# A change to a kernel

A Trainium2 kernel in raw Bass. Each change is traced through the code before it is run; then its result is given, and at the end why.

## The inputs

From the reference program:

~~~python
kernel_name = 'mk_prb_d1_jaxref_r8_3470d4'
~~~

The reference program's inputs, by name, type and shape:

~~~text
L0_attn_inputs: float32 [4, 1024, 128]
L0_attn_Wq: float32 [128, 128]
L0_attn_bq: float32 [128]
L0_attn_Wk: float32 [128, 128]
L0_attn_bk: float32 [128]
L0_attn_Wv: float32 [128, 128]
L0_attn_bv: float32 [128]
L0_attn_Wo: float32 [128, 128]
L0_attn_bo: float32 [128]
L0_ffn_w_gate: float32 [352, 128]
L0_ffn_w_up: float32 [352, 128]
L0_ffn_w_down: float32 [128, 352]
~~~

## The kernel

This version passes the check below. Parts that the changes do not touch are left out, as marked.

~~~python
from contextlib import ExitStack
import concourse.bass as bass
from concourse import mybir
F32 = mybir.dt.float32
BF16 = mybir.dt.bfloat16
I32 = mybir.dt.int32
ALU = mybir.AluOpType
ACT = mybir.ActivationFunctionType
AX = mybir.AxisListType
P = 128
B, S, E = 4, 1024, 128
H = 16
D = E // H
I = 352
NT = B * S // P
GT = 4
NG = B * S // (GT * P)
GW = GT * P
QUADS = H // 4
KT = S // P
HALF = S // 2
UNITS = 2 * KT
NU = B * QUADS * UNITS
BLK = 16
IC = [(0, 128), (128, 128), (256, I - 256)]
LN_EPS = 1e-5
LN_TILES = [slice(0, KT), slice(KT, NT)]
SCALE = float(D) ** -0.5
SLOPES = [2.0 ** (-8.0 * (h + 1) / H) for h in range(H)]
ROUND = 1.5 * 2.0 ** 22
EXP_BITS = 0x7F800000
TWO_ONES = 1 + (0x3F80 / 2 ** 23)
Q_PART = [0, 0, 0, 1, 1, 2]
K_PART = [0, 1, 2, 0, 1, 0]
C = len(Q_PART)
HROWS = D * C
ROW_BIAS = HROWS
ROW_MAX = ROW_BIAS + 3
ROW_END = ROW_MAX + 2
XROWS = P // 2
assert len(K_PART) == C and ROW_END <= XROWS
W_GATE, W_UP, W_DOWN = 0, 3 * P, 6 * P
W_END = 6 * P + I
PW = 2 * P
JOB_0 = W_END + 2 * PW
PI = 2 * I
NP = NT // 2
QKV_IN = 16 * 6
W_IN = 16 * 7
X_LOADS = 4
PARTS_IN = 16 * 6
GATHERED = 16 * 4
BIAS_IN = 16 * 2
MAX_IN = 16 * 2
LEAD = 22
CHUNKS = 2 * B * QUADS * UNITS
HALVES = 2 * B * QUADS
FFN_FIRST, FFN_LAST = 6, 229
AT_END = ("turn", "pvT")
IN_DVE_RING = ("pvT", "bvo")
def turn_unit(m):
    return (16 * m + 15 - LEAD) // 2 + 1
def chunk(pos):
    m, c = divmod(pos, 16)
    n, half = divmod(m, 2)
    x, g, qt = c % 2, c // 8, c // 2 % 4
    return m, n // QUADS, n % QUADS, half, x, g, qt
def unit_of(U):
    n, u = divmod(U, UNITS)
    return n // QUADS, n % QUADS, u // KT, u % KT
HEAD = tuple((x, g) for x in ((LEAD + 1) % 2, LEAD % 2) for g in range(2))
LAST = (CHUNKS - LEAD) // 2
RINGED = LAST + 1
TAIL_BANKS = 5
def head(U, j):
    return HEAD[j] if U < LAST else HEAD[2 * (j % 2) + j // 2]
FROM_XT = {("gate", 0): 1, ("gate", 1): 3, ("up", 0): 10, ("up", 1): 11, ("hT", 0): 21, ("hT", 1): 27,
           ("down", 0): 28, ("down", 1): 29}
ROUNDED = 13
def norm_unit(b):
    return 1 if b == 1 else 60 * b - 59
def parts_unit(g):
    return 60 * (g // 2 - 1) + 16 + 15 * (g % 2)
def plan():
    at, busy = {}, set()
    def put(first, *job):
        place = job[0] in AT_END
        while (first, place) in busy:
            first += 1
        busy.add((first, place))
        at[job] = first
        return first
    for U, job in enumerate(("bvo", "gT", "uT", "dT")):
        put(U, job)
    for m in range(HALVES):
        if m >= LEAD // 16:
            put(turn_unit(m), "turn", m)
        put(KT * (m + 1) + (2 if m + 1 < HALVES else 1), "pvT", m)
    for p in range(NP):
        start = FFN_FIRST + (FFN_LAST - FFN_FIRST) * p // (NP - 1)
        U = put(start, "xT", p)
        for kind in ("gate", "up", "hT", "down"):
            if kind == "hT":
                U += ROUNDED - 1
            for t in range(2):
                U = put(max(U + 1, start + FROM_XT[kind, t]), kind, p, t)
    for b in range(1, B):
        for g in (2 * b, 2 * b + 1):
            U = norm_unit(b) + 1 + 4 * (g % 2)
            for name in ("xnT", "q", "k"):
                U = put(U + 1, name, g)
            assert U < parts_unit(g)
            put(max(U, QUADS * UNITS * (b - 1) + 2) + 1, "v", g)
    U = 0
    for hb in range(2 * B):
        U = put(max(U, at["pvT", hb // 2 * 8 + 6 + hb % 2], at["down", 2 * hb + 1, 1] - 1) + 1, "ctxT", hb)
        for i in range(2):
            U = put(max(U, at["down", 2 * hb + 1, 1]) + 1 + i, "wo", hb, i)
    return at
AT = plan()
JOBS = {}
for _job, _unit in AT.items():
    JOBS.setdefault(_unit, []).append(_job)
def middle(U):
    return [job for job in JOBS.get(U, ()) if job[0] not in AT_END]
def end(U):
    return [job for job in JOBS.get(U, ()) if job[0] in AT_END]
def rings():
    act, dve = {}, {}
    def to_act(*key):
        act[key] = len(act)
    def to_dve(*key):
        dve[key] = len(dve)
    for g in range(2):
        for name in ("xnT", "q", "k", "v"):
            to_act(name, g)
    for pos in range(LEAD):
        to_dve("max", pos)
        if pos == 17:
            to_act("turn", 0)
    def to_ring(job):
        (to_dve if job[0] in IN_DVE_RING else to_act)(*job)
    for U in range(NU + 2 * KT):
        for i in range(2):
            if LEAD + 2 * U + i < CHUNKS:
                to_dve("max", LEAD + 2 * U + i)
            for j in (2 * i, 2 * i + 1):
                if U < NU:
                    to_act("exp", U, j)
            for job in middle(U) if i == 0 else ():
                to_ring(job)
        for job in end(U):
            to_ring(job)
    return act, dve
ST, MX = rings()
def attn_ffn(nc, x, wq, bq, wk, bk, wv, bv, wo, bo, wg, wu, wd, out):
    with ExitStack() as ctx:
        def sb(name, shape, dt):
            return ctx.enter_context(nc.sbuf_tensor(name, shape, dt))
        def psum(name, shape, dt):
            return ctx.enter_context(nc.psum_tensor(name, shape, dt))
        def sem(name):
            return ctx.enter_context(nc.semaphore(name))
# ... lines 164 to 191 left out
        q_rows = nc.dram_tensor("q_rows", [P, C, B * S], BF16, kind="Internal").ap()
        k_rows = nc.dram_tensor("k_rows", [P, C, B * S], BF16, kind="Internal").ap()
        bias_rows = nc.dram_tensor("bias_rows", [H, 3, S], BF16, kind="Internal").ap()
        m_rows = [nc.dram_tensor(f"m_rows{i}", [2, 2, 2, 4, P], BF16, kind="Internal").ap() for i in range(2)]
# ... lines 196 to 210 left out
        hid = sb("hid", [P, PI], F32)
        down_s = sb("down_s", [P, PW], F32)
        hq = sb("hq", [P, 2, 3 * P], F32)
        hqT = [sb(f"hqT{i}", [P, 3 * P], F32) for i in range(2)]
        zb = sb("zb", [P, JOB_0], F32)
        mb = sb("mb", [P, JOB_0], F32)
        am, scn, inv, sc = (sb(n, [P, JOB_0 // BLK], F32) for n in ("am", "scn", "inv", "sc"))
        dist, bias_f = probs[1][0:H, 0:2, :], probs[1][0:H, 2:4, :]
        dist, bias_f = (a.rearrange("h t s -> h (t s)") for a in (dist, bias_f))
        bias_p = probs[2][0:H, 0:3, :].rearrange("h t s -> h (t s)").bitcast(BF16).rearrange("h (c s) -> h c s", c=3)
        qkv_in = sem("qkv_in")
        w_in = sem("w_in")
        x_in = [sem(f"x_in{i}") for i in range(X_LOADS)]
        ident_ok = sem("ident_ok")
        ident_b_ok = sem("ident_b_ok")
        dist_ok = sem("dist_ok")
        pad_ok = sem("pad_ok")
        ones_ok = sem("ones_ok")
        v_zero_ok = sem("v_zero_ok")
        pool_step = sem("pool_step")
        dve_step = sem("dve_step")
        bias_ok = sem("bias_ok")
        bias_out = sem("bias_out")
        bias_in = [sem(f"bias_in{i}") for i in range(QUADS)]
        var_ok = sem("var_ok")
        std_ok = sem("std_ok")
        bqs_ok = sem("bqs_ok")
        ln_ok = sem("ln_ok")
        xn_ok = sem("xn_ok")
        two_parts_ok = sem("two_parts_ok")
        parts_ok = sem("parts_ok")
        parts_out = [sem(f"parts_out{i}") for i in range(2)]
        gathered = [sem(f"gathered{i}") for i in range(QUADS)]
        parts_max_ok = sem("parts_max_ok")
        m_out = [sem(f"m_out{i}") for i in range(2)]
        m_in = [sem(f"m_in{i}") for i in range(2)]
        st_full = sem("st_full")
        st_free = sem("st_free")
        mx_full = sem("mx_full")
        mx_free = sem("mx_free")
        pv_done = sem("pv_done")
        pv_kept = sem("pv_kept")
        bv_ok = sem("bv_ok")
        bo_ok = sem("bo_ok")
        xb_ok = sem("xb_ok")
        max_abs_ok = sem("max_abs_ok")
        inv_ok = sem("inv_ok")
        hid_ok = sem("hid_ok")
        down_ok = sem("down_ok")
        out_ok = sem("out_ok")
        z_ok = sem("z_ok")
        pow_ok = sem("pow_ok")
        quant_ok = sem("quant_ok")
        stored = [sem(f"stored{i}") for i in range(2)]
        x_tok = x.rearrange("b (t p) e -> (b t) p e", p=P)
        out_tok = out.rearrange("b (t p) e -> (b t) p e", p=P)
        block = ctx.enter_context(nc.Block())
        def blocks(ap):
            return ap.rearrange("p (n k) -> p n k", k=BLK)
        def spread(ap):
            return ap.unsqueeze(2).to_broadcast([ap.shape[0], ap.shape[1], BLK])
        tail = ST["exp", RINGED, 0]
        pvT_slot = MX["pvT", HALVES - 2] % 2
        def bank(*key):
            n = ST[key]
            if n >= tail and (n - tail) % TAIL_BANKS < 2:
                return mx[1 - pvT_slot][:, 512 * ((n - tail) % TAIL_BANKS):][:, 0:512]
            i = (n if n < tail else tail + (n - tail) % TAIL_BANKS - 2) % 3
            return low[:, 512 * i:512 * i + 512]
        def slot(*key):
            return mx[pvT_slot if key == ("pvT", HALVES - 1) else MX[key] % 2]
        def pair_x(p):
            return xn_s[p // 4 % 2][:, p % 4 * PW:(p % 4 + 1) * PW]
        def head_rows(x, end):
            return slice(XROWS * x, XROWS * x + end)
        def job_cols(job):
            return JOB_0 if job == 0 else PI + (PW if job + 1 < NP else 0)
        def x_cols(job):
            first = W_END if job == 0 else PI
            return [(first + i * PW, p) for i, p in enumerate((0, 1) if job == 0 else (job + 1,)) if p < NP]
        @block.sync
        def _(sp):
            for i in range(2):
                sp.sem_inc(stored[i], 16)
            q_flat = q_rows.rearrange("r c s -> (r c) s")
            k_flat = k_rows.rearrange("r c s -> (r c) s")
            def x_load(g):
                sp.dma_start(x_s[:, g * GW:(g + 1) * GW].rearrange("p (t e) -> p t e", e=E),
                             x_tok[g * GT:(g + 1) * GT].rearrange("t p e -> p t e")).then_inc(
                                 x_in[g * X_LOADS // NG], 16)
            for g in range(2):
                x_load(g)
            for dst, src in ((wq_s, wq), (wk_s, wk), (wv_s, wv)):
                sp.dma_start(dst[:], src).then_inc(qkv_in, 16)
            for dst, src in ((bq_s, bq), (bk_s, bk), (bv_s, bv)):
                sp.dma_start(dst[:], src.rearrange("(p a) -> p a", a=1)).then_inc(qkv_in, 16)
            for g in range(2, NG):
                x_load(g)
            for base, w in ((W_GATE, wg), (W_UP, wu)):
                sp.dma_start(w_all[:, base:base + 2 * P].rearrange("p (c k) -> p c k", k=P),
                             w[0:2 * P, :].rearrange("(c p) k -> p c k", p=P)).then_inc(w_in, 16)
                sp.dma_start(w_all[0:IC[2][1], base + 2 * P:base + 3 * P], w[2 * P:I, :]).then_inc(w_in, 16)
            sp.dma_start(w_all[:, W_DOWN:W_DOWN + I], wd).then_inc(w_in, 16)
            sp.dma_start(wo_s[:], wo).then_inc(w_in, 16)
            sp.dma_start(bo_s[:], bo.rearrange("(a e) -> a e", a=1).to_broadcast([P, E])).then_inc(w_in, 16)
            def part_rows(part):
                return slice(*((0, 3), (3, 5), (5, 6))[part])
            def q_part(g, part):
                to = q_rows[:, part_rows(part), g * GW:(g + 1) * GW]
                sp.dma_start(to, qk_p[g % 2][0][:, part:part + 1, :].to_broadcast([P, to.shape[1], GW])).then_inc(
                    parts_out[g % 2], 16)
            def k_parts(g, part):
                to = k_rows[:, part_rows(part), g * GW:(g + 1) * GW]
                sp.dma_start(to, qk_p[g % 2][1][:, 0:to.shape[1], :]).then_inc(parts_out[g % 2], 16)
            def parts_to_dram(g):
                sp.wait_ge(two_parts_ok, g + 1)
                q_part(g, 0)
                q_part(g, 1)
                k_parts(g, 1)
                k_parts(g, 2)
                sp.wait_ge(parts_ok, g + 1)
                q_part(g, 2)
                k_parts(g, 0)
            def gather(b, quad):
                r0, col = 32 * quad * C, b * S
                if b:
                    sp.wait_ge(st_free, ST["exp", ((b - 1) * QUADS + quad + 1) * UNITS - 1, 3] + 1)
                for i in range(2):
                    sp.wait_ge(parts_out[i], (b + 1) * PARTS_IN)
                for to, rows in ((q_op, q_flat), (k_op, k_flat)):
                    for x in range(2):
                        sp.dma_start(to[quad][XROWS * x:XROWS * x + HROWS, :, :],
                                     rows[r0:r0 + 4 * HROWS, col:col + S].rearrange(
                                         "(g x r) s -> x r g s", g=2, x=2)[x]).then_inc(gathered[quad], 16)
            def bias_rows_in(quad):
                for x in range(2):
                    sp.dma_start(k_op[quad][XROWS * x + ROW_BIAS:XROWS * x + ROW_MAX, :, :],
                                 bias_rows[4 * quad:4 * quad + 4].rearrange("(g x) c s -> x c g s", x=2)[x]).then_inc(
                                     bias_in[quad], 16)
            def max_rows(m):
                i, quad, half = m % 2, m // 2 % QUADS, m % 2
                sp.wait_ge(st_free, ST["turn", m] + 1)
                if m >= 2:
                    sp.wait_ge(m_in[i], m // 2 * MAX_IN)
                sp.dma_start(m_rows[i].rearrange("c x g t q -> (c x g t) q"), max_t[i][:]).then_inc(m_out[i], 16)
                sp.wait_ge(m_out[i], (m // 2 + 1) * 16)
                for part in range(2):
                    sp.dma_start(q_op[quad][ROW_MAX + part:P:XROWS, :, half * HALF:(half + 1) * HALF],
                                 m_rows[i][part].rearrange("x g t q -> x g (t q)")).then_inc(m_in[i], 16)
            def store(g, t0, t1):
                i = g % 2
                sp.wait_ge(out_ok, 2 * g + t1 * 2 // GT)
                sp.dma_start(out_tok[g * GT + t0:g * GT + t1].rearrange("t p e -> p t e"),
                             o_s[i][:, t0 * P:t1 * P].rearrange("p (t e) -> p t e", e=E)).then_inc(stored[i], 16)
            sp.wait_ge(bias_ok, 1)
            sp.dma_start(bias_rows, bias_p).then_inc(bias_out, 16)
            sp.wait_ge(ones_ok, 1)
            sp.wait_ge(bias_out, 16)
            for quad in range(QUADS):
                bias_rows_in(quad)
            for g in range(2):
                parts_to_dram(g)
            for quad in range(QUADS):
                gather(0, quad)
            max_rows(0)
            for U in range(NU + 2 * KT):
                for job in JOBS.get(U - 1, ()):
                    if job[0] == "turn":
                        max_rows(job[1])
                for g in range(2, NG):
                    if parts_unit(g) + 6 == U:
                        parts_to_dram(g)
                for b in range(1, B):
                    for quad in range(QUADS):
                        if max(parts_unit(2 * b + 1) + 7, (b - 1) * QUADS * UNITS + (quad + 1) * UNITS + 1) == U:
                            gather(b, quad)
                for job in JOBS.get(U - 3, ()):
                    if job[0] == "wo" and job[2] == 1:
                        if job[1] + 1 < NG:
                            store(job[1], 0, GT)
            for t in (0, GT // 2):
                store(NG - 1, t, t + GT // 2)
            for i in range(2):
                sp.wait_ge(stored[i], 16 + 16 * NG // 2 + 16 * i)
        @block.gpsimd
        def _(pool):
            steps = [0]
            def mark(ins):
                steps[0] += 1
                ins.then_inc(pool_step, 1)
            def settle():
                pool.wait_ge(pool_step, steps[0])
            def link(ins):
                mark(ins)
                settle()
            link(nc.gpsimd.memset(ident[:], 0.0))
            nc.gpsimd.affine_select(out=ident[:], in_=ident[:], compare_op=ALU.not_equal, fill=1.0, base=0,
                                    pattern=[[-1, P]], channel_multiplier=1).then_inc(ident_ok, 1)
            link(nc.gpsimd.memset(slope[:], 0.0))
            for h in range(H):
                link(nc.gpsimd.affine_select(out=slope[:], in_=slope[:], compare_op=ALU.not_equal, fill=SLOPES[h],
                                             base=-h, pattern=[[0, 1]], channel_multiplier=1))
# ... lines 413 to 421 left out
            def last_parts(g):
                i = g % 2
                pool.wait_ge(two_parts_ok, g + 1)
                nc.gpsimd.tensor_tensor(qk_p[i][0][:, 2, :], qk_r[i][0], qk_p[i][0][:, 1, :], ALU.subtract)
                nc.gpsimd.tensor_tensor(qk_p[i][1][:, 2, :], qk_r[i][1], qk_p[i][1][:, 1, :],
                                        ALU.subtract).then_inc(parts_ok, 1)
# ... lines 428 to 431 left out
            pool.wait_ge(ident_ok, 1)
            nc.gpsimd.tensor_scalar(bv_w[:], ident[:], 0.0, bv_s[:, 0:1], ALU.mult, ALU.add).then_inc(bv_ok, 1)
            def scale_to_grid(job):
                pool.wait_ge(inv_ok, job + 1)
                w, values = (W_END, w_all) if job == 0 else (PI, hid)
                mark(nc.gpsimd.tensor_tensor(blocks(zb[:, 0:w]), blocks(values[:]), spread(inv[:, 0:w // BLK]), ALU.mult))
                for c, p in x_cols(job):
                    mark(nc.gpsimd.tensor_tensor(blocks(zb[:, c:c + PW]), blocks(pair_x(p)),
                                                 spread(inv[:, c // BLK:(c + PW) // BLK]), ALU.mult))
                settle()
                pool.sem_inc(z_ok, 1)
            def add_power(job):
                w = job_cols(job)
                z, m = zb[:, 0:w], mb[:, 0:w]
                pool.wait_ge(pow_ok, job + 1)
                link(nc.gpsimd.tensor_scalar(m, m, 1.0, ROUND, ALU.max, ALU.mult))
                link(nc.gpsimd.tensor_tensor(z, z, m, ALU.add))
            def take_power(job):
                w = job_cols(job)
                z, m = zb[:, 0:w], mb[:, 0:w]
                link(nc.gpsimd.tensor_tensor(z, z, m, ALU.subtract))
            def scale_back(job):
                if job == 0:
                    mark(nc.gpsimd.tensor_tensor(blocks(w_all[:]), blocks(zb[:, 0:W_END]), spread(sc[:, 0:W_END // BLK]),
                                                 ALU.mult))
                else:
                    n = PI // BLK
                    if job >= 2:
                        pool.wait_ge(st_full, ST["hT", job - 2, 1] + 1)
                    mark(nc.gpsimd.tensor_tensor(
                        hq[:, :, 0:I].rearrange("p t (n k) -> p t n k", k=BLK),
# ... lines 463 to 472 left out
            def add_bias(b):
                pool.wait_ge(bo_ok, 1)
                for i in range(2):
                    group = x_s[:, b * S + i * GW:b * S + (i + 1) * GW].rearrange("p (t e) -> p t e", e=E)
                    ins = nc.gpsimd.tensor_tensor(group, group, bo_s[:].unsqueeze(1).to_broadcast([P, GT, E]), ALU.add)
                ins.then_inc(xb_ok, 1)
            def normalize(g):
                b, i = g // 2, g % 2
                pool.wait_ge(ln_ok, 2)
                for t in range(GT):
                    c = (i * GT + t) * P
                    ins = nc.gpsimd.tensor_scalar(xn_s[b % 2][:, c:c + P], x_s[:, b * S + c:b * S + c + P],
                                                  rstd[:, g * GT + t:g * GT + t + 1], nmr[:, g * GT + t:g * GT + t + 1],
                                                  ALU.mult, ALU.add)
                ins.then_inc(xn_ok, 1)
            def three_parts(g, j, name):
# ... lines 489 to 500 left out
            def swish(p):
                pool.wait_ge(st_free, ST["gate", p, 1] + 1)
                link(nc.gpsimd.tensor_scalar(tanh_s[:], tanh_s[:], 1.0, None, ALU.add))
                link(nc.gpsimd.tensor_tensor(gate_s[:], tanh_s[:], gate_s[:], ALU.mult))
            def hidden(p, t):
                half = slice(t * I, (t + 1) * I)
                pool.wait_ge(st_free, ST["up", p, t] + 1)
                link(nc.gpsimd.tensor_tensor(hid[:, half], gate_s[:, half], up_s[:, half], ALU.mult))
                pool.sem_inc(hid_ok, 1)
            def add_down(p, t):
                to = x_s[:, p * PW + t * P:p * PW + (t + 1) * P]
                pool.wait_ge(st_free, ST["down", p, t] + 1)
                pool.wait_ge(xb_ok, p // 4 + 1)
                link(nc.gpsimd.tensor_tensor(to, to, down_s[:, t * P:(t + 1) * P], ALU.add))
                pool.sem_inc(down_ok, 1)
            def add_wo(hb, i):
                to = o_s[hb % 2][:, i * PW:(i + 1) * PW]
                pool.wait_ge(st_free, ST["wo", hb, i] + 1)
                nc.gpsimd.tensor_tensor(to, to, x_s[:, hb * GW + i * PW:hb * GW + (i + 1) * PW], ALU.add).then_inc(out_ok, 1)
            def max_parts(m):
                pool.wait_ge(mx_free, MX["max", 16 * m + 15] + 1)
                if m >= 2:
                    pool.wait_ge(st_full, ST["turn", m - 2] + 1)
                link(nc.gpsimd.tensor_copy(neg_parts[m % 2][:, 0:16], neg_max[m % 2][:]))
                link(nc.gpsimd.tensor_tensor(neg_parts[m % 2][:, 16:32], neg_max[m % 2][:], neg_parts[m % 2][:, 0:16],
                                             ALU.subtract))
                pool.sem_inc(parts_max_ok, 1)
# ... lines 528 to 533 left out
            for U in range(NU + 2 * KT):
# ... lines 535 to 540 left out
                for job in JOBS.get(U - 1, ()):
                    if job[0] == "gate" and job[2] == 1:
                        swish(job[1])
                    elif job[0] == "up":
                        hidden(job[1], job[2])
                    elif job[0] == "down":
                        add_down(job[1], job[2])
                    elif job[0] == "wo" and job[1] + 1 < NG:
                        add_wo(job[1], job[2])
                for p in range(NP):
                    up = AT["up", p, 1]
                    if U == up + 5:
                        scale_to_grid(p + 1)
                    if U == up + 7:
                        add_power(p + 1)
                    if U == up + 9:
                        take_power(p + 1)
                    if U == up + 10:
                        scale_back(p + 1)
                for g in range(2, NG):
                    if U == norm_unit(g // 2):
                        normalize(g)
# ... lines 563 to 567 left out
        def _(act):
            def std(part):
                act.wait_ge(var_ok, part + 1)
                ln_part = ln[:, :, LN_TILES[part]]
                nc.scalar.activation(ln_part[:, 1, :], ln_part[:, 0, :], ACT.Sqrt).then_inc(std_ok, 1)
            def full(*key):
                act.wait_ge(st_full, ST[key] + 1)
            def normalize(g):
                for t in range(GT):
                    ins = nc.scalar.activation(xn_s[0][:, (g * GT + t) * P:(g * GT + t + 1) * P],
                                               x_s[:, (g * GT + t) * P:(g * GT + t + 1) * P], ACT.Identity,
                                               scale=rstd[:, g * GT + t:g * GT + t + 1],
                                               bias=nmr[:, g * GT + t:g * GT + t + 1])
                ins.then_inc(xn_ok, 1)
            def keep_xnT(g):
                full("xnT", g)
                if g >= 2:
                    act.wait_ge(st_full, ST["v", g - 2] + 1)
                nc.scalar.copy(xnT_s[g % 2][:], bank("xnT", g)).then_inc(st_free, 1)
            def keep_q(g):
                full("q", g)
                if g >= 2:
                    act.wait_ge(parts_ok, g - 1)
                if g < 2:
                    nc.scalar.activation(qk_p[g][0][:, 0, :], bank("q", g), ACT.Identity, bias=bqs_s[:, 0:1], scale=SCALE)
                nc.scalar.activation(qk_f[g % 2][0][:], bank("q", g), ACT.Identity, bias=bqs_s[:, 0:1],
                                     scale=SCALE).then_inc(st_free, 1)
            def keep_k(g):
                full("k", g)
                if g < 2:
                    nc.scalar.activation(qk_p[g][1][:, 0, :], bank("k", g), ACT.Identity, bias=bk_s[:, 0:1])
                nc.scalar.activation(qk_f[g % 2][1][:], bank("k", g), ACT.Identity, bias=bk_s[:, 0:1]).then_inc(st_free, 1)
            def keep_v(g):
                b, i = g // 2, g % 2
                full("v", g)
                act.wait_ge(v_zero_ok, min(b, 1) + 1)
                if b >= 2:
                    act.wait_ge(pv_done, (b - 1) * QUADS * UNITS)
                nc.scalar.copy(v_op[b % 2][:, i * GT:(i + 1) * GT, :, 0:D].rearrange("p t h d -> p (t h) d"),
                               bank("v", g).rearrange("p (c d) -> p c d", d=D)).then_inc(st_free, 1)
            def exponential(U, j):
                if U < NU:
                    x, g = head(U, j)
                    full("exp", U, j)
                    nc.scalar.activation(probs[U % 3][:, 2 * g + x, :], bank("exp", U, j), ACT.Exp).then_inc(st_free, 1)
            def keep_turn(m):
                full("turn", m)
                if m >= 2:
                    act.wait_ge(m_out[m % 2], m // 2 * 16)
                nc.scalar.copy(max_t[m % 2][:], bank("turn", m)[0:32, 0:64].bitcast(BF16)).then_inc(st_free, 1)
            def job_on_scalar(job):
                kind, p = job[0], job[1] if len(job) > 1 else 0
                if kind == "xT":
                    full("xT", p)
                    if p:
                        act.wait_ge(st_full, ST["up", p - 1, 1] + 1)
                    nc.scalar.copy(xqT[:], bank("xT", p)[:, 0:PW]).then_inc(st_free, 1)
                elif kind == "gate":
                    t = job[2]
                    full("gate", p, t)
                    if p:
                        act.wait_ge(hid_ok, 2 * p)
                    nc.scalar.activation(tanh_s[:, t * I:(t + 1) * I], bank("gate", p, t)[:, 0:I], ACT.Tanh, scale=0.5)
                    nc.scalar.mul(gate_s[:, t * I:(t + 1) * I], bank("gate", p, t)[:, 0:I], 0.5).then_inc(st_free, 1)
                elif kind == "up":
                    t = job[2]
                    full("up", p, t)
                    if p:
                        act.wait_ge(hid_ok, 2 * p)
                    nc.scalar.copy(up_s[:, t * I:(t + 1) * I], bank("up", p, t)[:, 0:I]).then_inc(st_free, 1)
                elif kind == "down":
                    t = job[2]
                    full("down", p, t)
                    if p:
                        act.wait_ge(down_ok, 2 * p - 1 + t)
                    nc.scalar.copy(down_s[:, t * P:(t + 1) * P], bank("down", p, t)[:, 0:P]).then_inc(st_free, 1)
                elif kind == "wo" and p + 1 < NG:
                    i = job[2]
                    full("wo", p, i)
                    act.wait_ge(stored[p % 2], (p // 2 + 1) * 16)
                    nc.scalar.copy(o_s[p % 2][:, i * PW:(i + 1) * PW], bank("wo", p, i)[:, 0:PW]).then_inc(st_free, 1)
                elif kind == "hT":
                    t = job[2]
                    full("hT", p, t)
                    if p:
                        act.wait_ge(st_full, ST["down", p - 1, t] + 1)
                    nc.scalar.copy(hqT[t][:], bank("hT", p, t)[:, 0:3 * P]).then_inc(st_free, 1)
                elif kind == "xnT":
                    keep_xnT(p)
# ... lines 657 to 669 left out
                elif kind in ("gT", "uT"):
                    full(kind)
                    nc.scalar.copy((gT_s if kind == "gT" else uT_s)[:], bank(kind)[:, 0:I]).then_inc(st_free, 1)
                elif kind == "dT":
                    full("dT")
# ... lines 675 to 694 left out
            for U in range(NU + 2 * KT):
                if 3 <= U < NU:
                    act.wait_ge(pv_done, U - 2)
                for j in range(4):
                    exponential(U, j)
                    if j == 0 and U % KT == 1 and KT < U <= NU + 1:
# ... lines 701 to 704 left out
                        nc.scalar.copy(pv_s[:], pv).then_inc(pv_kept, 1)
                    for job in middle(U) if j == 1 else ():
                        job_on_scalar(job)
                for job in end(U):
                    job_on_scalar(job)
        @block.vector
        def _(dve):
            count = [0]
            def mark(ins):
                count[0] += 1
                ins.then_inc(dve_step, 1)
            def settle():
                dve.wait_ge(dve_step, count[0])
            def link(ins):
                mark(ins)
                settle()
            def full(*key):
                dve.wait_ge(mx_full, MX[key] + 1)
            def norm_stats(part):
                tiles = LN_TILES[part]
                for load in range(tiles.start * X_LOADS // NT, tiles.stop * X_LOADS // NT):
                    dve.wait_ge(x_in[load], 16 * NG // X_LOADS)
                    for t in range(load * NT // X_LOADS, (load + 1) * NT // X_LOADS):
                        mark(nc.vector.bn_stats(stats[:, t, :], x_s[:, t * P:(t + 1) * P]))
                settle()
                for t in range(tiles.start, tiles.stop):
                    mark(nc.vector.bn_aggr(mv[:, t, :], stats[:, t, :]))
                settle()
                nc.vector.tensor_scalar(ln[:, 0, tiles], mv[:, tiles, 1], LN_EPS, None, ALU.add).then_inc(var_ok, 1)
            def norm_scale(part):
                tiles = LN_TILES[part]
                var, std, r, w0, w1 = (ln[:, k, tiles] for k in range(5))
                dve.wait_ge(var_ok, part + 1)
                dve.wait_ge(std_ok, part + 1)
                link(nc.vector.reciprocal(r, std))
                link(nc.vector.tensor_tensor(w0, r, r, ALU.mult))
                link(nc.vector.tensor_tensor(w1, w0, var, ALU.mult))
                link(nc.vector.tensor_scalar(w0, w1, -0.5, 1.5, ALU.mult, ALU.add))
                link(nc.vector.tensor_tensor(rstd[:, tiles], w0, r, ALU.mult))
                link(nc.vector.tensor_tensor(w1, mv[:, tiles, 0], rstd[:, tiles], ALU.mult))
                nc.vector.tensor_scalar(nmr[:, tiles], w1, -1.0, None, ALU.mult).then_inc(ln_ok, 1)
            def alibi():
                dve.wait_ge(dist_ok, 1)
                link(nc.vector.tensor_scalar(bias_f, dist, slope[:, 0:1], None, ALU.mult))
                link(nc.vector.tensor_copy(bias_p[:, 0, :], bias_f))
                link(nc.vector.tensor_tensor(dist, bias_f, bias_p[:, 0, :], ALU.subtract))
                link(nc.vector.tensor_copy(bias_p[:, 1, :], dist))
                nc.vector.tensor_tensor(bias_p[:, 2, :], dist, bias_p[:, 1, :], ALU.subtract).then_inc(bias_ok, 1)
            def two_parts(g):
                for j, name in ((0, "q"), (1, "k")):
                    dve.wait_ge(st_free, ST[name, g] + 1)
                    link(nc.vector.tensor_tensor(qk_r[g][j], qk_f[g][j][:], qk_p[g][j][:, 0, :], ALU.subtract))
                    ins = nc.vector.tensor_copy(qk_p[g][j][:, 1, :], qk_r[g][j])
                ins.then_inc(two_parts_ok, 1)
            def weight_maxima():
                dve.wait_ge(w_in, W_IN)
                dve.wait_ge(pad_ok, 2)
                n = W_END // BLK
                mark(nc.vector.tensor_reduce(am[:, 0:n], blocks(w_all[:]), AX.X, ALU.max, apply_absolute_value=True))
            def x_maxima(job):
                for c, p in x_cols(job):
                    dve.wait_ge(xn_ok, p // 2 + 1)
                    mark(nc.vector.tensor_reduce(am[:, c // BLK:(c + PW) // BLK], blocks(pair_x(p)), AX.X, ALU.max,
                                                 apply_absolute_value=True))
            def hidden_maxima(job, t):
                n = I // BLK
                dve.wait_ge(hid_ok, 2 * (job - 1) + t + 1)
                mark(nc.vector.tensor_reduce(am[:, t * n:(t + 1) * n], blocks(hid[:, t * I:(t + 1) * I]), AX.X, ALU.max,
                                             apply_absolute_value=True))
            def block_scales(job):
                n = job_cols(job) // BLK
                settle()
                if job:
                    dve.wait_ge(quant_ok, job)
                mark(nc.vector.tensor_scalar(sc[:, 0:n], am[:, 0:n], 1.0 / 6.0, 1e-12, ALU.mult, ALU.max))
                mark(nc.vector.tensor_scalar(scn[:, 0:n], am[:, 0:n], (1.0 + 2.0 ** -22) / 6.0, 1e-12,
                                             ALU.mult, ALU.max))
            def block_inverses(job):
                n = job_cols(job) // BLK
                settle()
                nc.vector.reciprocal(inv[:, 0:n], scn[:, 0:n]).then_inc(inv_ok, 1)
            def powers(job):
                w = job_cols(job)
                dve.wait_ge(z_ok, job + 1)
                nc.vector.tensor_scalar(mb[:, 0:w].bitcast(I32), zb[:, 0:w].bitcast(I32), EXP_BITS, None,
                                        ALU.bitwise_and).then_inc(pow_ok, 1)
            def reduce_chunk(pos):
                m, b, quad, half, x, g, qt = chunk(pos)
                to = neg_max[m % 2][:, 8 * x + 4 * g + qt:8 * x + 4 * g + qt + 1]
                full("max", pos)
                if pos % 16 == 0 and m >= 2:
                    dve.wait_ge(parts_max_ok, m - 1)
                nc.vector.tensor_reduce(to, slot("max", pos)[:], AX.X, ALU.max, negate=True).then_inc(mx_free, 1)
                if pos == 15:
                    dve.wait_ge(mx_free, MX["max", pos] + 1)
                    link(nc.vector.tensor_copy(neg_parts[m % 2][:, 0:16], neg_max[m % 2][:]))
                    nc.vector.tensor_tensor(neg_parts[m % 2][:, 16:32], neg_max[m % 2][:], neg_parts[m % 2][:, 0:16],
                                            ALU.subtract).then_inc(parts_max_ok, 1)
            def job_on_vector(job):
                kind, p = job[0], job[1] if len(job) > 1 else 0
                if kind == "pvT":
                    b, quad, half = p // 8, p // 2 % QUADS, p % 2
                    full("pvT", p)
                    heads = slot("pvT", p)[:, 0:512].rearrange("p (t h c) -> p t h c", h=4, c=32)
                    if b >= 2 and quad == 0 and half == 0:
                        dve.wait_ge(st_full, ST["ctxT", 2 * b - 3] + 1)
                    link(nc.vector.reciprocal(pv_r[:].rearrange("p (t h) -> p t h", h=4), heads[:, :, :, D]))
                    nc.vector.tensor_tensor(
                        ctx_s[b % 2][:, 4 * half:4 * half + 4, 32 * quad:32 * quad + 32].rearrange(
                            "p t (h d) -> p t h d", d=D), heads[:, :, :, 0:D],
                        pv_r[:].rearrange("p (t h) -> p t h", h=4).unsqueeze(3).to_broadcast([P, 4, 4, D]),
                        ALU.mult).then_inc(mx_free, 1)
                elif kind == "bvo":
                    full("bvo")
                    link(nc.vector.tensor_tensor(bo_s[:], slot("bvo")[:, 0:P], bo_s[:], ALU.add))
                    dve.sem_inc(mx_free, 1)
                    dve.sem_inc(bo_ok, 1)
            mark(nc.vector.memset(v_op[0][:], 0.0))
            norm_stats(0)
            norm_scale(0)
            settle()
            nc.vector.memset(v_op[0][:, :, :, D:D + 1], 1.0).then_inc(v_zero_ok, 1)
            alibi()
            dve.wait_ge(ident_ok, 1)
            nc.vector.tensor_copy(ident_b[:], ident[:]).then_inc(ident_b_ok, 1)
            for g in range(2):
                two_parts(g)
            norm_stats(1)
            norm_scale(1)
            weight_maxima()
            x_maxima(0)
            block_scales(0)
            block_inverses(0)
            for pos in range(LEAD):
                if pos == 8:
                    powers(0)
                reduce_chunk(pos)
            def add_last_wo(hb, i):
                to = o_s[hb % 2][:, i * PW:(i + 1) * PW]
                dve.wait_ge(st_full, ST["wo", hb, i] + 1)
                dve.wait_ge(down_ok, 2 * NP)
                dve.wait_ge(stored[hb % 2], (hb // 2 + 1) * 16)
                nc.vector.tensor_tensor(to, bank("wo", hb, i)[:, 0:PW], x_s[:, hb * GW + i * PW:hb * GW + (i + 1) * PW],
                                        ALU.add).then_inc(out_ok, 1)
            for U in range(NU + 2 * KT):
                for i in range(2):
                    pos = LEAD + 2 * U + i
                    for job in middle(U) if i == 1 else ():
                        if job[0] in IN_DVE_RING:
                            job_on_vector(job)
                        elif job[0:2] == ("wo", NG - 1):
                            add_last_wo(job[1], job[2])
                    if pos < CHUNKS:
                        reduce_chunk(pos)
                    for p in range(NP):
                        up0, up1 = AT["up", p, 0], AT["up", p, 1]
                        if (U, i) == (up0 + 1, 1):
                            x_maxima(p + 1)
                        if (U, i) == (up0 + 2, 1):
                            hidden_maxima(p + 1, 0)
                        if (U, i) == (up1 + 2, 1):
                            hidden_maxima(p + 1, 1)
                        if (U, i) == (up1 + 3, 1):
                            block_scales(p + 1)
                        if (U, i) == (up1 + 4, 1):
                            block_inverses(p + 1)
                        if (U, i) == (up1 + 6, 1):
                            powers(p + 1)
                for job in end(U):
                    job_on_vector(job)
        @block.tensor
        def _(pe):
            def free_bank(*key):
                if ST[key] >= tail:
                    if ST[key] < tail + 2:
                        pe.wait_ge(mx_free, MX["max", CHUNKS - 1] + 1)
                    pe.wait_ge(st_free, ST[key] - TAIL_BANKS + 1)
                elif ST[key] >= 3:
                    pe.wait_ge(st_free, ST[key] - 2)
            def free_slot(*key):
                if key == ("pvT", HALVES - 1):
                    pe.wait_ge(mx_free, MX["pvT", HALVES - 2] + 1)
                elif MX[key] >= 2:
                    pe.wait_ge(mx_free, MX[key] - 1)
            def project(name, g):
                i = g % 2
                free_bank(name, g)
                if name == "xnT":
                    pe.wait_ge(xn_ok, g + 1)
                    for t in range(GT):
                        c = (i * GT + t) * P
                        ins = nc.tensor.transpose(bank("xnT", g)[:, t * P:(t + 1) * P], xn_s[g // 2 % 2][:, c:c + P], ident[:])
                    ins.then_inc(st_full, 1)
                    return
                pe.wait_ge(st_free, ST["xnT", g] + 1)
                if name == "v":
                    for t in range(GT):
                        ins = nc.tensor.matmul(bank("v", g)[:, t * P:(t + 1) * P], xnT_s[i][:, t * P:(t + 1) * P], wv_s[:],
                                               start=True, stop=True)
                    ins.then_inc(st_full, 1)
                else:
                    nc.tensor.matmul(bank(name, g), (wq_s if name == "q" else wk_s)[:], xnT_s[i][:],
                                     start=True, stop=True).then_inc(st_full, 1)
            def half_chunk(pos, kh):
# ... lines 909 to 915 left out
                if kh == 0:
                    free_slot("max", pos)
                ins = nc.tensor.matmul(slot("max", pos)[:, 512 * kh:512 * kh + 512], q, k, start=True, stop=True)
                if kh == 1:
                    ins.then_inc(mx_full, 1)
            def turn(m):
                free_bank("turn", m)
                pe.wait_ge(ident_b_ok, 1)
                pe.wait_ge(parts_max_ok, m + 1)
                nc.tensor.transpose(bank("turn", m)[0:32, 0:64].bitcast(BF16), neg_parts[m % 2][:],
                                    ident_b[:]).then_inc(st_full, 1)
            def score(U, j):
                b, quad, half, kt = unit_of(U)
                x, g = head(U, j)
                r = head_rows(x, ROW_END)
                if j == 0 and kt == 0:
                    m = U // KT
                    pe.wait_ge(m_in[m % 2], (m // 2 + 1) * MAX_IN)
                free_bank("exp", U, j)
                nc.tensor.matmul(bank("exp", U, j), k_op[quad][r, g, kt * P:(kt + 1) * P],
                                 q_op[quad][r, g, half * HALF:(half + 1) * HALF], start=True, stop=True).then_inc(st_full, 1)
            def value_product(U):
                b, quad, half, kt = unit_of(U)
                if kt == 0 and U:
                    pe.wait_ge(pv_kept, U // KT)
                if U % (QUADS * UNITS) == 0:
                    pe.wait_ge(st_free, ST["v", 2 * b + 1] + 1)
                pe.wait_ge(st_free, ST["exp", U, 3] + 1)
                for hh in range(4):
                    ins = nc.tensor.matmul(pv[32 * hh:32 * hh + 32, :], v_op[b % 2][:, kt, 4 * quad + hh, :],
                                           probs[U % 3][:, hh, :], start=(kt == 0), stop=(kt == KT - 1),
                                           tile_position=(0, 32 * hh))
                ins.then_inc(pv_done, 1)
            def job_on_array(job):
                kind, p = job[0], job[1] if len(job) > 1 else 0
                if kind == "xT":
                    free_bank("xT", p)
                    pe.wait_ge(quant_ok, max(p, 1))
                    for t in range(2):
                        ins = nc.tensor.transpose(bank("xT", p)[:, t * P:(t + 1) * P], xq[p % 2][:, t * P:(t + 1) * P], ident[:])
                    ins.then_inc(st_full, 1)
                elif kind == "gate":
                    t = job[2]
                    free_bank("gate", p, t)
                    pe.wait_ge(st_free, max(ST["xT", p], ST["gT",]) + 1)
                    nc.tensor.matmul(bank("gate", p, t)[:, 0:I], xqT[:, t * P:(t + 1) * P], gT_s[:],
                                     start=True, stop=True).then_inc(st_full, 1)
                elif kind == "up":
                    t = job[2]
                    free_bank("up", p, t)
                    pe.wait_ge(st_free, max(ST["xT", p], ST["uT",]) + 1)
                    nc.tensor.matmul(bank("up", p, t)[:, 0:I], xqT[:, t * P:(t + 1) * P], uT_s[:],
                                     start=True, stop=True).then_inc(st_full, 1)
                elif kind == "hT":
                    t = job[2]
                    free_bank("hT", p, t)
                    pe.wait_ge(quant_ok, p + 2)
                    for c in range(3):
                        ins = nc.tensor.transpose(bank("hT", p, t)[:, c * P:(c + 1) * P], hq[:, t, c * P:(c + 1) * P],
                                                  ident[:])
                    ins.then_inc(st_full, 1)
                elif kind == "down":
                    t = job[2]
                    free_bank("down", p, t)
                    pe.wait_ge(st_free, max(ST["hT", p, t], ST["dT",]) + 1)
                    for c, (_, n) in enumerate(IC):
                        ins = nc.tensor.matmul(bank("down", p, t)[:, 0:P], hqT[t][0:n, c * P:(c + 1) * P],
                                               dT_s[0:n, c * P:(c + 1) * P], start=(c == 0), stop=(c == 2))
                    ins.then_inc(st_full, 1)
# ... lines 985 to 1015 left out
                elif kind in ("gT", "uT"):
                    free_bank(kind)
                    pe.wait_ge(quant_ok, 1)
                    base = W_GATE if kind == "gT" else W_UP
                    for c, (i0, n) in enumerate(IC):
                        ins = nc.tensor.transpose(bank(kind)[:, i0:i0 + n], w_all[0:n, base + c * P:base + (c + 1) * P],
# ... lines 1022 to 1043 left out
            for U in range(NU + 2 * KT):
                for i in range(2):
# ... lines 1046 to 1051 left out
                    if 0 < U <= NU and i == 1:
                        value_product(U - 1)
                    for job in middle(U) if i == 0 else ():
                        job_on_array(job)
                for job in end(U):
                    job_on_array(job)
_INS = ["L0_attn_inputs", "L0_attn_Wq", "L0_attn_bq", "L0_attn_Wk", "L0_attn_bk", "L0_attn_Wv", "L0_attn_bv",
        "L0_attn_Wo", "L0_attn_bo", "L0_ffn_w_gate", "L0_ffn_w_up", "L0_ffn_w_down"]
_OUTS = [((B, S, E), "float32")]
def kernel(**inputs):
# ... lines 1062 to 1067 left out
    for name in _INS:
        a = _np.ascontiguousarray(inputs[name])
        arrays[f"in_{name}_dram"] = a
        args.append(nc.dram_tensor(f"in_{name}_dram", a.shape, _mybir.dt.from_np(a.dtype), kind="ExternalInput").ap())
    for i, (shape, dtype) in enumerate(_OUTS):
        dt = _mybir.dt.from_np(_np.dtype(dtype))
        args.append(nc.dram_tensor(f"out_{i}_dram", shape, dt, kind="ExternalOutput").ap())
# ... lines 1075 to 1078 left out
~~~

## The check

Each version is built for the chip and then run in the instruction-level simulator with its race detector on. The run must end, and the outputs must be finite and agree with the reference within bounds. A version can fail by a data race, a semaphore race, a deadlock, NaN or inf, wrong values, a read of memory that it has not written, or a refusal by the build. The simulator fills memory that was never written with NaN and refuses most reads of bytes that still belong to an earlier tile.

## Change 1, to the kernel above

~~~diff
--- before.py
+++ after.py
@@ -55,7 +55,7 @@
 LEAD = 22
 CHUNKS = 2 * B * QUADS * UNITS
 HALVES = 2 * B * QUADS
-FFN_FIRST, FFN_LAST = 6, 229
+FFN_FIRST, FFN_STEP = 6, 15
 AT_END = ("turn", "pvT")
 IN_DVE_RING = ("pvT", "bvo")
 def turn_unit(m):
@@ -74,8 +74,8 @@
 TAIL_BANKS = 5
 def head(U, j):
     return HEAD[j] if U < LAST else HEAD[2 * (j % 2) + j // 2]
-FROM_XT = {("gate", 0): 1, ("gate", 1): 3, ("up", 0): 10, ("up", 1): 11, ("hT", 0): 21, ("hT", 1): 27,
-           ("down", 0): 28, ("down", 1): 29}
+FROM_XT = {("gate", 0): 2, ("gate", 1): 4, ("up", 0): 7, ("up", 1): 9, ("hT", 0): 23, ("hT", 1): 26,
+           ("down", 0): 28, ("down", 1): 31}
 ROUNDED = 13
 def norm_unit(b):
     return 1 if b == 1 else 60 * b - 59
@@ -97,13 +97,13 @@
             put(turn_unit(m), "turn", m)
         put(KT * (m + 1) + (2 if m + 1 < HALVES else 1), "pvT", m)
     for p in range(NP):
-        start = FFN_FIRST + (FFN_LAST - FFN_FIRST) * p // (NP - 1)
+        start = FFN_FIRST + FFN_STEP * p
         U = put(start, "xT", p)
-        for kind in ("gate", "up", "hT", "down"):
-            if kind == "hT":
-                U += ROUNDED - 1
-            for t in range(2):
-                U = put(max(U + 1, start + FROM_XT[kind, t]), kind, p, t)
+        for kind, t in FROM_XT:
+            U = U + (ROUNDED if (kind, t) == ("hT", 0) else 1)
+            if p + 1 < NP or kind in ("gate", "up"):
+                U = max(U, start + FROM_XT[kind, t])
+            U = put(U, kind, p, t)
     for b in range(1, B):
         for g in (2 * b, 2 * b + 1):
             U = norm_unit(b) + 1 + 4 * (g % 2)
~~~

### Trace

1. Hunks in order.
 - Constants: `FFN_LAST` becomes `FFN_STEP = 15`.
 - `FROM_XT`: new unit offsets for gate, up, hT and down.
 - `plan()`: pair starts become `6 + 15*p`. hT 0 goes 13 units after up 1, and the offsets bind hT/down only for the last pair.
 - `JOBS`, the `ST` ring and hence `bank(...)` numbers follow. So do the pool and vector steps keyed to `AT["up", p, ...]`, and `ctxT`/`wo`. No buffer, semaphore or operand shape is edited.

2. Plan by hand. NP = 16, NU = 256, loops run to U = 271. Units 0 to 3 hold bvo, gT, uT, dT.
 - p=0: xT 6, gate 8/10, up 13/15, hT 28/29, down 30/31.
 - p=1: xT 21, gate 23/25. Up wants 28, but 28 to 31 are busy, so up 32/33, hT 46/47, down 48/49.
 - p=2: xT 36, gate 38/40, up 43/45, hT 58/59, down 60/61.
 - The pattern alternates: p=13 has up 212/213, hT 226; p=14 has xT 216, up 223/225, hT 238/239, down 240/241.
 - p=15: xT 231, gate 233/235, up 242/243, hT 256/257, down 259/262.
 The dict order of `FROM_XT` gives the needed kind order.

3. Is every hT late enough? `scale_back(p + 1)` is at up1+10 and the array waits `quant_ok, p + 2` at up1+13. `ROUNDED` = 13 replaces the former 12 plus 1, so the minimum distance is unchanged. The increment of `quant_ok` is in lines left out.

4. The gap from up1 of an odd pair to up0 of the next shrinks to 10 units (33 to 43). Does `hid` get overwritten while job 2 needs it? Pool runs `scale_to_grid(2)` at 38, add 40, take 42, back 43; `hidden(2,0)` comes at 44. `scale_to_grid` ends in `settle()` and waited `inv_ok`, after the vector maxima that read `hid`. That order closes it.

5. `am`, `sc`, `scn`, `inv`, `mb`: vector for p=1 does x_maxima 33, hidden 34 and 35, scales 36, inverses 37, powers 39. For p=2 x_maxima is at 44. `block_scales(3)` at 48 waits `quant_ok, 3`, supplied by the pool at 43. No step of one job crosses the next, and the wait points backwards in units.

6. `xqT`, `tanh_s`, `gate_s`: the xT(2) copy at 36 waits st_full of up(1,1), issued at 33. Gate(2,0) at 38 waits `hid_ok, 4`, raised by the pool at 34. Swish(2) at 41 precedes hidden at 44. If xT had landed before up1 of the previous pair a cycle would arise; the margin is 3 units at its narrowest (33 to 36), and 6 for the last pair (225 to 231).

7. `xq` and `hq`: xT(p) needs `quant_ok >= p`; xT(3) at 51 against scale_back(2) at 43, xT(15) at 231 against 223. `scale_back(job)` waits `ST["hT", job - 2, 1] + 1`: scale_back(3) at 55 after hT(1,1) at 47; job 16 at 253 after hT(14,1) at 239. The rest of scale_back is left out.

8. `hqT` and `down_s`: hT(p,t) copying waits st_full of down(p-1,t), which is planned earlier (31 before 46). Down(p,t) waits `down_ok, 2 * p - 1 + t`, exactly the count after add_down(p-1,t). Both hold.

9. `xn_s` reuse: normalize for b=2 at U=61 overwrites `xn_s[0]`. Pair 3 is last read by job 2 at pool unit 38. For b=3 at 121, pair 7 is read by job 6 at up1(5)+5 = 98. In the other direction, the FFN jobs first read pair 8 at 104, after 61, and pair 12 at 164, after 121.

10. Projection jobs are displaced. b=1: xnT/q/k at 4, 5, 7 and 11, 12, 14, with v at 9, 16. b=2: k at 67 and 74, v at 69, 80. b=3: k at 127, 134, v at 131, 140. The assertion `U < parts_unit(g)` compares 7<16, 14<31, 67<76, 74<91, 127<136, 134<151. v(4) waits `pv_done` 64, issued at unit 64; v(6) needs 128, issued at unit 128. v(7) at 140 precedes use at 192.

11. Does `ctxT` slip too far? ctxT(0) comes before its wo at 84/86, and ctxT(1) is at 87. `ctx_s[0]` is reused by pvT(16) at 138, which waits st_full of ctxT(1): issued at 87. ctxT(2) is 142, wo 144/146; ctxT(3) 147, wo 154/157, before pvT(24) at 202. Then ctxT(4) 187, wo 189/191; ctxT(5) 200, wo 202/204; ctxT(6) 251, wo 252/254; ctxT(7) 263, wo 264/266. All lie below 272 and each wo follows its down.

12. `o_s` and stores: wo(2) at 144 needs `stored[0]` 32, and store(0) is in the SP list at U=89. wo(6) needs 64, with store(4) at 194; wo(7) needs 64 on `stored[1]`, with store(5) at 207. Final counts 80 and 96 match the stores.

13. Ring and banks. Tail begins at `ST["exp", 246, 0]`. Max chunks end at U=244 and pvT 29 is at 242, so the mx half lent to the ring is guarded by `MX["max", CHUNKS - 1] + 1`; pvT 30 and 31 use the other half. MX contains none of the moved jobs. `wo(7,*)` are consumed without a `st_free` increment; could a later key count on them? They are the last two keys (down1, ctxT, wo0, wo1), and wo1's wait in `free_bank` is only for ST-4, which predates down(15,1). In-order counts stay exact, and each bank's refill waits for its reader.

14. `out_ok`: add_last_wo waits `down_ok, 32`, given by the pool after add_down(15,1) at 263, behind add_wo(6,1) at 255 in its FIFO. The counts keep their meaning.

15. `add_down` waits `xb_ok` on the pool's own stream. Its first calls per batch are now at 31, 91, 151, 211, some units earlier than before. The calls of add_bias are in left-out lines, so whether they precede cannot be read here. x_s itself is normalised at 1, 61, 121, well before the adds.

16. Weighing: no printed wait points forward in the new plan, and no buffer loses its ordering. The riskiest new access is `hidden(2,0)` overwriting `hid`, closed by the `inv_ok` wait and `settle()` in scale_to_grid plus pool order. The remaining doubt is the unseen placement of add_bias, which could only bring a hang. The forecast is a pass.

Verdict before the run: it passes the check (chance of passing: 86 in 100).

### Result

The version failed with a semaphore race.

~~~text
SemaphoreRace: DVE (I-6341) increments semaphore 151:out_ok from 14 to 15 and is not ordered after SP (I-462)'s wait for it >= 14, which can be met by Pool (I-1645) (incremented it to 14) and also by this update: on hardware the wait may pass after either.
~~~

## Trying a fix

The message says that the `DVE` raise of `out_ok` from 14 to 15, in `add_last_wo(7, 0)`, is unordered against the `SP` wait for 14 in `store(6, 0, GT)`, which Pool's `add_wo(6, 1)` should meet. The new condition `if p + 1 < NP or kind in ("gate", "up")` exempts the last pair's hT and down from the offsets; steps 1 and 2 read it backwards. Pair 15 has up at 238/240, hT at 253/254 and down at 255/256. So `wo(6, 1)`, wanting 254, lands at 257, and Pool runs `add_down(15, 1)` before `add_wo(6, 1)`. `down_ok` 32 therefore no longer covers `out_ok` 14. A repair must order the vector raise after all fourteen Pool raises; a direct wait does so under any plan and keeps the new one.

~~~diff
--- before.py
+++ after.py
@@ -845,4 +845,5 @@
                 dve.wait_ge(down_ok, 2 * NP)
                 dve.wait_ge(stored[hb % 2], (hb // 2 + 1) * 16)
+                dve.wait_ge(out_ok, 2 * hb)
                 nc.vector.tensor_tensor(to, bank("wo", hb, i)[:, 0:PW], x_s[:, hb * GW + i * PW:hb * GW + (i + 1) * PW],
                                         ALU.add).then_inc(out_ok, 1)
~~~

With `hb` = 7 the wait is for 14, so the raise to 15 follows every increment that `store(6, 0, GT)` counts. Pool's fourteenth raise depends on `wo(6, 1)` at 257 and on `store(4, 0, GT)`, neither of which needs `add_last_wo`, so no cycle is visible. The second call's wait is already met by the same fourteen. A second fault hidden in the left-out lines is the remaining risk, and a small one. Chance of passing: 90 in 100.

The patched version passed the check.

The run confirms that the added wait closes the reported race and that none of the check's faults follows; the patched version was not run on a chip. The patch cures the fault: the first vector raise now follows all fourteen that `store(6, 0, GT)` counts. In the second call the wait asks for nothing new. Given up is the freedom of the last vector adds to run before Pool's `add_wo(6, 1)` has finished. The plan stays whole. The try's "must" was too strict: a repair could also order the vector raise after the `SP` wait for 14.

## Why change 1 failed

The rule that decides the case is that of a wait for at least a count. An increment that the wait did not count is safe if it is ordered after the wait, or after the increments that the wait counted. It races only when it is ordered after neither, and the race detector applies that rule.

Before the change the second way held. `wo(6, 1)` was at unit 254 and `down(15, 1)` at 258, so Pool issued `add_down(15, 1)` behind `add_wo(6, 1)`, and the vector engine's wait for `down_ok` carried that order with no wait of its own on `out_ok`.

On a chip the failing version has no wait that excludes an early pass. If the vector raise came while the count stood at 13, it would make it 14, and the store could read `o_s[0]` before Pool's last add into it.

The trace in hindsight. Step 14 went wrong, though its argument was of the right kind: order behind the counted Pool increments is enough. It put `add_wo(6, 1)` at 255 and `add_down(15, 1)` at 263. By the code's condition Pool has `add_down(15, 1)` at 257 and `add_wo(6, 1)` at 258, the other way round, so "The counts keep their meaning" does not follow.

The units came from step 1, which took the offsets to bind hT and down only for the last pair, where the condition exempts just that pair. Step 2's alternating pattern and step 11's 252/254 for wo(6) rest on it. Some units in steps 4 to 10, elsewhere in step 11, in step 12 and in step 15 come from it too, and step 13's list of the last keys leaves out `wo(6, 1)`, which comes between down1 and ctxT. Step 15 puts the first `add_down` calls at 31, 91, 151 and 211, earlier than before; the code has them at 35, 95, 155 and 215, none earlier than before. Step 12 found the final 80 and 96, which are right, but they say nothing of which engine meets a wait for 14.

Step 16's "no buffer loses its ordering" is false: the store of `o_s[0]` loses its order behind Pool's last add into it. The diff does not touch the lines that use `out_ok`; the change reaches them only through the units in `plan()`.

To carry over. When a change moves units in a plan, list every semaphore that several engines or DMAs increment. For each wait for at least a count, check that every increment the wait does not count is ordered after the wait or after the increments that the wait counts. Recount the planned units from the code's conditions before resting any order on them.
